# Rework of how the per-query negated score maxima reach the score matmul (PE transpose and masked DVE write in place of a diagonal-and-ones broadcast), with its semaphores and bank handovers

A Trainium2 kernel in raw Bass, reviewed for correctness before it was run.

## The reference

~~~python
import numpy as np
import jax
import jax.numpy as jnp
def _softmax(x, axis=-1):
    return jax.nn.softmax(x, axis=axis)
def _gelu(x):
    return jax.nn.gelu(x, approximate=True)
def _silu(x):
    return jax.nn.silu(x)
def _sigmoid(x):
    return jax.nn.sigmoid(x)
def _layernorm(x, axis=-1, eps=1e-05):
    m = jnp.mean(x, axis=axis, keepdims=True)
    v = jnp.var(x, axis=axis, keepdims=True)
    return (x - m) / jnp.sqrt(v + eps)
def _scatter_add(tgt, idx, src, axis=0):
    return tgt.at[idx].add(src)
def _segment_sum(src, seg, n):
    return jax.ops.segment_sum(src, seg, n)
kernel_name = 'mk_seq_preln_d1_jaxref_r8_87dfdf'
def setup_inputs(seed: int=0):
    np.random.seed(seed)
    _w = jnp.asarray
    def _L0_attn_setup():
        import jax, jax.numpy as jnp
        import numpy as np
        B, N, D = (4, 256, 128)
        H, HD = (16, 64)
        MAX_SEQ = 512
        INNER = H * HD
        def _rope_tables(n, head_dim):
            inv_freq = 1.0 / 10000.0 ** (jnp.arange(0, head_dim, 2, dtype=jnp.float32) / head_dim)
            pos = jnp.arange(n, dtype=jnp.float32)
            ang = pos[:, None] * inv_freq[None, :]
            return (jnp.sin(ang), jnp.cos(ang))
        key = jax.random.key(seed)
        ks = jax.random.split(key, 5)
        s = 0.02
        return {'x': jax.random.normal(ks[0], (B, N, D), dtype=jnp.float32), 'ln_gamma': jnp.ones((D,), jnp.float32), 'ln_beta': jnp.zeros((D,), jnp.float32), 'w_qkv': jax.random.normal(ks[1], (D, 3 * INNER), dtype=jnp.float32) * s, 'w_out': jax.random.normal(ks[2], (INNER, D), dtype=jnp.float32) * s, 'b_out': jnp.zeros((D,), jnp.float32)}
    _L0_attn_in = _L0_attn_setup()
    def _L0_ffn_setup():
        import jax, jax.numpy as jnp
        import numpy as np
        BLOCK = 16
        _GRID = jnp.array([0.0, 0.5, 1.0, 1.5, 2.0, 3.0, 4.0, 6.0], dtype=jnp.float32)
        _MID = jnp.array([0.25, 0.75, 1.25, 1.75, 2.5, 3.5, 5.0], dtype=jnp.float32)
        def fp4_quant_dequant(x):
            shape = x.shape
            xb = x.reshape(shape[:-1] + (shape[-1] // BLOCK, BLOCK))
            scale = jnp.max(jnp.abs(xb), axis=-1, keepdims=True) / 6.0
            scale = jnp.maximum(scale, jnp.float32(1e-12))
            xn = xb / scale
            idx = jnp.searchsorted(_MID, jnp.abs(xn))
            q = _GRID[idx] * jnp.sign(xn) * scale
            return q.reshape(shape)
        def fp4_linear(x, w):
            xq = fp4_quant_dequant(x)
            wq = fp4_quant_dequant(w)
            return jnp.einsum('bsk,nk->bsn', xq, wq)
        key = jax.random.key(seed)
        k1, k2, k3, k4 = jax.random.split(key, 4)
        H, I = (128, 352)
        x = jax.random.normal(k1, (4, 512, H), dtype=jnp.float32)
        w_gate = jax.random.normal(k2, (I, H), dtype=jnp.float32) * 0.02
        w_up = jax.random.normal(k3, (I, H), dtype=jnp.float32) * 0.02
        w_down = jax.random.normal(k4, (H, I), dtype=jnp.float32) * 0.02
        return {'x': x, 'w_gate': w_gate, 'w_up': w_up, 'w_down': w_down}
    _L0_ffn_in = _L0_ffn_setup()
    _d = {'L0_attn_x': _L0_attn_in['x'], 'L0_attn_ln_gamma': _L0_attn_in['ln_gamma'], 'L0_attn_ln_beta': _L0_attn_in['ln_beta'], 'L0_attn_w_qkv': _L0_attn_in['w_qkv'], 'L0_attn_w_out': _L0_attn_in['w_out'], 'L0_attn_b_out': _L0_attn_in['b_out'], 'L0_ffn_w_gate': _L0_ffn_in['w_gate'], 'L0_ffn_w_up': _L0_ffn_in['w_up'], 'L0_ffn_w_down': _L0_ffn_in['w_down']}
    _x0 = _d['L0_attn_x']
    _d['L0_attn_x'] = jax.random.normal(jax.random.fold_in(jax.random.key(seed), 1), (4, 1024, 128), dtype=_x0.dtype)
    del _x0
    return _d
def reference(L0_attn_x, L0_attn_ln_gamma, L0_attn_ln_beta, L0_attn_w_qkv, L0_attn_w_out, L0_attn_b_out, L0_ffn_w_gate, L0_ffn_w_up, L0_ffn_w_down):
    def _L0_attn_ref(x, ln_gamma, ln_beta, w_qkv, w_out, b_out):
        import jax, jax.numpy as jnp
        import numpy as np
        B, N, D = (4, 256, 128)
        H, HD = (16, 64)
        MAX_SEQ = 512
        INNER = H * HD
        def _rope_tables(n, head_dim):
            inv_freq = 1.0 / 10000.0 ** (jnp.arange(0, head_dim, 2, dtype=jnp.float32) / head_dim)
            pos = jnp.arange(n, dtype=jnp.float32)
            ang = pos[:, None] * inv_freq[None, :]
            return (jnp.sin(ang), jnp.cos(ang))
        b, n, d = x.shape
        mu = jnp.mean(x, axis=-1, keepdims=True)
        var = jnp.var(x, axis=-1, keepdims=True)
        xn = (x - mu) / jnp.sqrt(var + 1e-05) * ln_gamma + ln_beta
        qkv = xn @ w_qkv
        q, k, v = jnp.split(qkv, 3, axis=-1)
        def to_heads(t):
            return t.reshape(b, n, H, HD).transpose(0, 2, 1, 3)
        q, k, v = (to_heads(q), to_heads(k), to_heads(v))
        sin, cos = _rope_tables(n, HD)
        sin = sin[None, None]
        cos = cos[None, None]
        half = HD // 2
        def rotate(t):
            t1, t2 = (t[..., :half], t[..., half:])
            return jnp.concatenate([t1 * cos - t2 * sin, t2 * cos + t1 * sin], axis=-1)
        qr, kr = (rotate(q), rotate(k))
        scale = HD ** (-0.5)
        scores = jnp.einsum('bhid,bhjd->bhij', qr, kr) * scale
        probs = jax.nn.softmax(scores, axis=-1)
        out = jnp.einsum('bhij,bhjd->bhid', probs, v)
        out = out.transpose(0, 2, 1, 3).reshape(b, n, INNER)
        return out @ w_out + b_out
    def _L0_ffn_ref(x, w_gate, w_up, w_down):
        import jax, jax.numpy as jnp
        import numpy as np
        BLOCK = 16
        _GRID = jnp.array([0.0, 0.5, 1.0, 1.5, 2.0, 3.0, 4.0, 6.0], dtype=jnp.float32)
        _MID = jnp.array([0.25, 0.75, 1.25, 1.75, 2.5, 3.5, 5.0], dtype=jnp.float32)
        def fp4_quant_dequant(x):
            shape = x.shape
            xb = x.reshape(shape[:-1] + (shape[-1] // BLOCK, BLOCK))
            scale = jnp.max(jnp.abs(xb), axis=-1, keepdims=True) / 6.0
            scale = jnp.maximum(scale, jnp.float32(1e-12))
            xn = xb / scale
            idx = jnp.searchsorted(_MID, jnp.abs(xn))
            q = _GRID[idx] * jnp.sign(xn) * scale
            return q.reshape(shape)
        def fp4_linear(x, w):
            xq = fp4_quant_dequant(x)
            wq = fp4_quant_dequant(w)
            return jnp.einsum('bsk,nk->bsn', xq, wq)
        gate = fp4_linear(x, w_gate)
        y = fp4_linear(x, w_up)
        h = jax.nn.silu(gate) * y
        return fp4_linear(h, w_down)
    x = L0_attn_x
    x = x + _L0_attn_ref(_layernorm(x, axis=-1), L0_attn_ln_gamma, L0_attn_ln_beta, L0_attn_w_qkv, L0_attn_w_out, L0_attn_b_out)
    x = x + _L0_ffn_ref(_layernorm(x, axis=-1), L0_ffn_w_gate, L0_ffn_w_up, L0_ffn_w_down)
    return x
_drawn_inputs = setup_inputs
def setup_inputs(seed=0):
    import zlib
    import numpy as np
    out = dict(_drawn_inputs(seed))
    spreads = {'L0_attn_ln_gamma': (1.0, 0.6),
     'L0_attn_ln_beta': (0.0, 0.473),
     'L0_attn_b_out': (0.0, 0.1)}
    factors = {'L0_attn_w_qkv': 3.289,
     'L0_attn_w_out': 3.333,
     'L0_ffn_w_gate': 5.669,
     'L0_ffn_w_up': 5.512,
     'L0_ffn_w_down': 5.537}
    for name, (base, spread) in spreads.items():
        noise = np.random.default_rng([zlib.crc32(name.encode()), seed]).standard_normal(out[name].shape)
        drawn = base * np.exp(spread * noise) if base else spread * noise
        out[name] = jnp.asarray(drawn.astype(out[name].dtype))
    for name, factor in factors.items():
        out[name] = (out[name] * factor).astype(out[name].dtype)
    return out
~~~

## The kernel before

This version passed the check below.

Parts that the change does not touch are left out, as marked.

~~~python
from contextlib import ExitStack
import numpy as np
import concourse.bass as bass
from concourse import mybir
F32 = mybir.dt.float32
F32R = mybir.dt.float32r
I32 = mybir.dt.int32
ALU = mybir.AluOpType
ACT = mybir.ActivationFunctionType
AX = mybir.AxisListType
PART = 128
BATCH, TOKENS, D = 4, 1024, 128
HEADS, HD = 16, 64
INNER = HEADS * HD
FFN = 352
BLOCK = 16
EPS = 1e-5
SCALE = HD ** -0.5
TILES = BATCH * TOKENS // PART
TPB = TOKENS // PART
PPB = HEADS // 2
PAIRS = BATCH * PPB
JT = TOKENS // PART
CH = 512
RING = 4
KSL = [(0, 128), (128, 128), (256, FFN - 256)]
GT = 4
GROUPS = TILES // GT
ROUND_C = 1.5 * 2.0 ** 22
TIES_DOWN = 1.0 - 2.0 ** -22
EXPONENT = 0x7F800000
RSQRT_SEED = 0x5F3759DF
# ... lines 33 to 45 left out
def each(scale, blocks):
    return scale[:, 0:blocks].unsqueeze(2).broadcast_to([PART, blocks, BLOCK])
def block_program(nc, ctx, x_d, gamma_d, beta_d, wqkv_d, wout_d, bout_d, wg_d, wu_d, wd_d,
                  cos_d, sin_d, ident_d, sums_d, recips_d, out_d):
    def sb(name, shape, dt=F32):
        return ctx.enter_context(nc.sbuf_tensor(name, shape, dt))
    def sem(name):
        return ctx.enter_context(nc.semaphore(name))
    resid = sb("resid", [PART, TILES, D])
    xnT = sb("xnT", [PART, TILES * PART])
    cos = sb("cos", [PART, TOKENS])
    sin = sb("sin", [PART, TOKENS])
    ident = sb("ident", [PART, PART])
    ones_r = sb("ones_r", [PART, PART], F32R)
    ones = sb("ones", [PART, HD])
    gamma = sb("gamma", [PART, 1])
    beta = sb("beta", [PART, 1])
    bout = sb("bout", [PART, D])
    xbT = sb("xbT", [PART, 2, TOKENS])
    wqkv = sb("wqkv", [PART, 2, 3, PART])
    wout = sb("wout", [PART, D])
    kq = sb("kq", [PART, 4, TOKENS])
    raw, swp = [kq[:, 1], kq[:, 3]], [kq[:, 0], kq[:, 2]]
    stack1 = sb("stack1", [PART, 2, 2, 2, TOKENS], F32R)
    stack2 = sb("stack2", [PART, 2, 2, 2, TOKENS], F32R)
    v = sb("v", [PART, 2, JT, PART])
    negmax2 = sb("negmax2", [PART, 2, TPB, 2])
    negmax = sb("negmax", [PART, 2, TPB])
    diag = sb("diag", [PART, 2, 2, GT, PART], F32R)
    probs = sb("probs", [PART, RING, 2, TOKENS])
    psum_keys = sb("psum_keys", [PART, 2, TOKENS])
    oT = sb("oT", [PART, 2, TOKENS])
    rsum = sb("rsum", [PART, TOKENS])
    spread = sb("spread", [PART, 2 * TOKENS // PART])
    amax = sb("amax", [PART, 96])
    qrecip = sb("qrecip", [PART, 96])
    qscale = sb("qscale", [PART, 96])
    wgT = sb("wgT", [PART, FFN])
# ... lines 84 to 91 left out
    W_COLS = 6 * D + FFN
# ... lines 93 to 104 left out
    st = [ctx.enter_context(nc.psum_tensor(f"st{i}", [PART, CH], F32)) for i in range(4)]
    po = [ctx.enter_context(nc.psum_tensor(f"po{i}", [PART, CH], F32)) for i in range(2)]
    ms = [ctx.enter_context(nc.psum_tensor(f"ms{i}", [PART, CH], F32)) for i in range(2)]
    consts_in, x_in, ffw_in = sem("consts_in"), [sem(f"x{b}_in") for b in range(BATCH)], sem("ffw_in")
    step = sem("step")
    const_done, k2_ones = sem("const_done"), sem("k2_ones")
    bias_added = sem("bias_added")
    xn_done, xnT_ps, xnT_done = sem("xn_done"), sem("xnT_ps"), sem("xnT_done")
    wq_done, wT_ps, wT_done = sem("wq_done"), sem("wT_ps"), sem("wT_done")
    pair_in, wout_in = [sem("even_pair_in"), sem("odd_pair_in")], sem("wout_in")
    kq_ps, kq_raw, swap_in = sem("kq_ps"), sem("kq_raw"), [sem("swap_k_in"), sem("swap_q_in")]
    v_ps, v_ready = sem("v_ps"), sem("v_ready")
    rotated, hi_done = sem("rotated"), sem("hi_done")
    k_lo_done, q_lo_done = sem("k_lo_done"), sem("q_lo_done")
    stack1_in, stack2_in = [sem("stack1a_in"), sem("stack1b_in")], sem("stack2_in")
    max_ps, max_done = sem("max_ps"), sem("max_done")
    diag_done, nm_ps, negm_ready = sem("diag_done"), sem("nm_ps"), sem("negm_ready")
    st_ps, exp_done, pv_ps, key_sum = sem("st_ps"), sem("exp_done"), sem("pv_ps"), sem("key_sum")
    sum_ps, sum_copied, recip_done = sem("sum_ps"), sem("sum_copied"), sem("recip_done")
    sums_out, sums_in, recips_out, recips_in = (sem(n) for n in ("sums_out", "sums_in", "recips_out", "recips_in"))
    o_copied = sem("o_copied")
    norm_done, op_ps, acc_done = sem("norm_done"), sem("op_ps"), sem("acc_done")
    w_val_done, y_own_done = sem("w_val_done"), sem("y_own_done")
    y_val_done, yq_done, yT_ps, yT_done = sem("y_val_done"), sem("yq_done"), sem("yT_ps"), sem("yT_done")
    h_own_done = sem("h_own_done")
    y_staged, gu_ps, tanh_done, h_done = sem("y_staged"), sem("gu_ps"), sem("tanh_done"), sem("h_done")
    h_val_done, hq_done, hT_ps, hT_done = sem("h_val_done"), sem("hq_done"), sem("hT_ps"), sem("hT_done")
    down_ps, y_done, stored, pool_step = sem("down_ps"), sem("y_done"), sem("stored"), sem("pool_step")
    LOOP_FROM, LOOP_TO = 2, PAIRS // 2 - 1
    UNITS = (
        ("V0", "V1", "O0", "O1", "M0", ""),
        ("M1", "M2", "M3", "K0", "K1", "M4"),
        ("M5", "S0", "S1", "M6", "M7", "M8"),
        ("M9", "K2", "K3", "M10", "M11", "M12"),
        ("M13", "M14", "M15", "M16", "", "M17"),
        ("", "B0", "B1", "M18", "M19", "M20"),
        ("M21", "M22", "M23", "M24", "M25", "M26"),
        ("M27", "M28", "", "M29", "M30", "M31"))
    STEPS_OF_BANK = ((0,), (1, 2), (3,), (4, 5))
    HI_AT = [(4, 1), (5, 3)]
    BEFORE = tuple((P, P % 2) for P in range(-2, 2 * LOOP_FROM))
    AFTER = tuple((P, P % 2) for P in range(2 * LOOP_TO, PAIRS + 2))
    OWN = 4
    def over_pairs(engine, pair, after={}):
        for P, par in BEFORE:
# ... lines 150 to 173 left out
    def _(sp):
# ... lines 175 to 180 left out
        for tile, src in ((ident, ident_d), (cos, cos_d), (sin, sin_d)):
            sp.dma_start(tile[:, :], src).then_inc(consts_in, 16)
        wait(sp, const_done, 1)
        for m, w in enumerate((wg_d, wu_d)):
            for c, (k0, kn) in enumerate(KSL):
# ... lines 186 to 188 left out
        def load_pair(X, xpar, before):
            batch_at = address(sp, ((X // PPB) % BATCH) * TOKENS)
            w_at = address(sp, (X % PPB) * PART)
            wait(sp, v_ps, 2 * before + 2)
            sp.dma_start(xbT[:, xpar, :], xnT[:, bass.ds(batch_at, TOKENS)]).then_inc(pair_in[xpar], 16)
            sp.dma_start(wqkv[:, xpar, :, :],
                         wqkv_d.rearrange("d (s c) -> d s c", s=3)[:, :, bass.ds(w_at, PART)])\
# ... lines 196 to 201 left out
        def pair(P, par):
            has_p, has_n, has_l, has_f, has_g = parts(P)
            N, L, F, npar = P + 1, P + 2, P - 1, 1 - par
            if has_n:
                waits(sp, (k_lo_done, N + 1), (q_lo_done, N + 1), (st_ps, 32 * P))
                for a in range(2):
                    head = kq[HD * a:HD * a + HD]
                    for rows, slots in ((slice(0, HD), slice(0, 4, 2)), (slice(HD, PART), slice(1, 3))):
                        sp.dma_start(stack1[rows, npar, a].bitcast(F32), head[:, slots]).then_inc(stack1_in[a], 16)
                for a in range(2):
                    head = kq[HD * a:HD * a + HD]
                    sp.dma_start(stack2[0:HD, npar, a].bitcast(F32), head[:, 0:4:3]).then_inc(stack2_in, 16)
            if has_l and not (isinstance(P, int) and P + 3 >= PAIRS):
                load_pair(P + 3, npar, N)
            if has_f:
                wo_at = address(sp, (F % PPB) * PART)
                wait(sp, op_ps, 2 * F)
                sp.dma_start(wout[:, :], wout_d[bass.ds(wo_at, PART), :]).then_inc(wout_in, 16)
            if has_l:
                swap_halves(L, 0)
            if has_f:
                wait(sp, sum_copied, 2 * F + 2)
                sp.dma_start(sums_d, rsum[0:PART:HD, :]).then_inc(sums_out, 16)
                wait(sp, sums_out, 16 * F + 16)
                sp.dma_start(spread[:, :], sums_d.rearrange("a (p j) -> (a p) j", j=16)).then_inc(sums_in, 16)
# ... lines 227 to 238 left out
        with sp.Fori(0, GROUPS) as g:
            tile_at = address(sp, g * GT)
            sp.wait_ge(y_done, g + 1)
            sp.dma_start(out_d[bass.ds(tile_at, GT), :, :].rearrange("t p d -> p t d"),
                         resid[:, bass.ds(tile_at, GT), :]).then_inc(stored, 16)
        sp.wait_ge(stored, 16 * GROUPS)
    @block.gpsimd
    def _(pool):
        nc.gpsimd.memset(ones[:, :], 1.0)
        nc.gpsimd.memset(ones_r[:, :].bitcast(F32), 1.0)
        nc.gpsimd.memset(w_raw[:, :], 0.0).then_inc(const_done, 1)
        pool.wait_ge(const_done, 1)
        nc.gpsimd.memset(stack2[HD:PART, :, :, 0].bitcast(F32), 0.0).then_inc(const_done, 1)
        pool.wait_ge(const_done, 2)
        nc.gpsimd.memset(stack2[HD:HD + 1, :, :, 0].bitcast(F32), 1.0).then_inc(k2_ones, 1)
        pool.wait_ge(k2_ones, 1)
        adds = 2 * (JT - 1)
        LO_AT = 3
        def add_tile(P, jt):
            wait(pool, exp_done, 32 * P + 4 * jt + 4)
            if jt == 1:
                wait(pool, sum_ps, 2 * P)
            for a in range(2):
                first = probs[:, 0, a, :] if jt == 1 else psum_keys[:, a, :]
                if jt > 1:
                    pool.wait_ge(key_sum, adds * P + 2 * (jt - 2) + a + 1)
                nc.gpsimd.tensor_tensor(psum_keys[:, a, :], first, probs[:, jt % RING, a, :], ALU.add)\
                  .then_inc(key_sum, 1)
        def pair(P, par):
            has_p, has_n, has_l, has_f, has_g = parts(P)
            for jt in range(1, JT):
                if has_p:
                    add_tile(P, jt)
                if has_l and jt == LO_AT:
                    wait(pool, hi_done, 2 * (P + 2) + 1)
                    nc.gpsimd.tensor_tensor(raw[0], raw[0], swp[0], ALU.subtract).then_inc(k_lo_done, 1)
        STEPS = 2
        def round_and_scale(val, exp, scale, blocks, step):
            b3 = val.rearrange("p (b k) -> p b k", k=BLOCK)
            nc.gpsimd.tensor_tensor(val, val, exp, ALU.add).then_inc(pool_step, 1)
            pool.wait_ge(pool_step, step + 1)
            nc.gpsimd.tensor_tensor(val, val, exp, ALU.subtract).then_inc(pool_step, 1)
            pool.wait_ge(pool_step, step + 2)
            return nc.gpsimd.tensor_tensor(b3, b3, each(scale, blocks),
                                           ALU.mult)
        def weights_and_bias():
            pool.wait_ge(w_val_done, 1)
            round_and_scale(w_quant[:, 0:W_COLS], w_work[:, 0:W_COLS], qscale, W_COLS // BLOCK, 0).then_inc(wq_done, 1)
            pool.wait_ge(consts_in, 96)
            pool.wait_ge(xn_done, TILES)
            with pool.Fori(0, BATCH) as b:
                t = resid[:, bass.ds(b * TPB, TPB), :]
# ... lines 291 to 293 left out
        for g in range(OWN, GROUPS):
            pool.wait_ge(y_val_done, g - OWN + 1)
            round_and_scale(y_val[g], y_exp[g % 2], q_scale[g % 2], CH // BLOCK, STEPS * (g - OWN + 1))\
                .then_inc(yq_done, 1)
        def quantise_h(g, q):
            wait(pool, h_val_done, g + 1)
            round_and_scale(h_all[q], h_exp[q], q_scale[q], GT * FFN // BLOCK, STEPS * (g + GROUPS - OWN + 1))\
                .then_inc(hq_done, 1)
# ... lines 302 to 306 left out
    def _(act):
        act.wait_ge(consts_in, 96)
        def copy_xnT(b):
            for c in range(2):
                act.wait_ge(xnT_ps, 2 * b + c + 1)
                nc.scalar.activation(xnT[:, b * TOKENS + c * CH:b * TOKENS + (c + 1) * CH], ms[c][:, :], ACT.Identity,
                                     bias=beta[:, 0:1], scale=gamma[:, 0:1]).then_inc(xnT_done, 1)
# ... lines 314 to 317 left out
        def ffn_weights():
            for m, wT in enumerate((wgT, wuT)):
                act.wait_ge(wT_ps, m + 1)
                nc.scalar.activation(wT[:, :], st[m][:, 0:FFN], ACT.Copy).then_inc(wT_done, 1)
            act.wait_ge(wT_ps, 3)
            nc.scalar.activation(wdT[:, 0:2, :].rearrange("p c d -> p (c d)"), st[2][:, 0:2 * D], ACT.Copy)\
              .then_inc(wT_done, 1)
            kn = KSL[2][1]
            nc.scalar.activation(wdT[0:kn, 2, :], st[2][0:kn, 2 * D:3 * D], ACT.Copy).then_inc(wT_done, 1)
        def exp(P, par, jt, g):
            a, c = g // 2, g % 2
            wait(act, st_ps, 32 * P + 4 * jt + g + 1)
            if g == 0:
                wait(act, pv_ps, JT * P + jt - RING + 1)
                if jt >= RING:
                    wait(act, key_sum, 14 * P + 2 * max(jt - RING, 1))
                else:
                    wait(act, key_sum, 14 * (P - 1) + 2 * (jt + RING))
            nc.scalar.activation(probs[:, jt % RING, a, bass.ts(c, CH)], st[g][:, :], ACT.Exp,
                                 scale=SCALE).then_inc(exp_done, 1)
        def kq_evac(L, u):
            s, c = u // 2, u % 2
            wait(act, kq_ps, 4 * L + u + 1)
            if u == 0:
                for semaphore in (*stack1_in, stack2_in):
                    wait(act, semaphore, 32 * L)
            nc.scalar.activation(raw[s][:, bass.ts(c, CH)], ms[u % 2][:, :], ACT.Copy).then_inc(kq_raw, 1)
        def v_evac(N, npar, h):
            wait(act, v_ps, 2 * N + h + 1)
            if h == 0:
                wait(act, pv_ps, JT * (N - 1))
            nc.scalar.activation(v[:, npar, 4 * h:4 * h + 4, :],
                                 ms[h][:, :].rearrange("p (t d) -> p t d", t=4), ACT.Copy).then_inc(v_ready, 1)
        def hi(N, s):
            wait(act, rotated, 2 * N + s + 1)
            nc.scalar.activation(swp[s].bitcast(F32R), raw[s], ACT.Copy).then_inc(hi_done, 1)
        def sum_copy(F, c):
            wait(act, sum_ps, 2 * F + c + 1)
            wait(act, norm_done, 2 * (F - 1) + c + 1)
            nc.scalar.activation(rsum[:, bass.ts(c, CH)], ms[c][:, :], ACT.Copy).then_inc(sum_copied, 1)
        def negm_copy(N, npar, u):
            a, c = u // 2, u % 2
            wait(act, nm_ps, 4 * N + u + 1)
            if u == 0:
                wait(act, st_ps, 32 * (N - 1))
            nc.scalar.activation(stack2[HD:PART, npar, a, 1, bass.ts(c, CH)], ms[u % 2][HD:PART, :],
                                 ACT.Copy).then_inc(negm_ready, 1)
        def pair(P, par):
            has_p, has_n, has_l, has_f, has_g = parts(P)
            N, L, F, npar = P + 1, P + 2, P - 1, 1 - par
            if has_f:
                for c in range(2):
                    wait(act, pv_ps, JT * (F + 1))
                    if c == 0:
                        wait(act, op_ps, 2 * F - 2)
                    nc.scalar.activation(oT[:, npar, bass.ts(c, CH)], po[c][:, :], ACT.Copy).then_inc(o_copied, 1)
            for jt in range(JT):
                for g in range(4):
                    if has_p:
                        exp(P, par, jt, g)
                    for unit in (UNITS[jt][i] for i in STEPS_OF_BANK[g]):
                        kind, u = unit[:1], int(unit[1:] or 0)
                        if kind == "V" and has_n:
                            v_evac(N, npar, u)
                        if kind == "S" and has_f:
                            sum_copy(F, u)
                        if kind == "K" and has_l:
                            kq_evac(L, u)
                        if kind == "B" and has_n:
                            negm_copy(N, npar, u)
                    if has_l and (jt, g) in HI_AT:
                        hi(L, HI_AT.index((jt, g)))
            if has_n:
                negm_copy(N, npar, 2)
                negm_copy(N, npar, 3)
        def copy_yT(groups):
            act.wait_ge(pair_in[0], 32 * (PAIRS // 2 + 1))
            for g in groups:
                act.wait_ge(yT_ps, g + 1)
                nc.scalar.activation(yT[:, g * CH:(g + 1) * CH], ms[g % 2][:, :], ACT.Copy).then_inc(yT_done, 1)
        over_pairs(act, pair, {-2: other_batches, -1: ffn_weights, PAIRS: lambda: copy_yT(range(4)),
                               PAIRS + 1: lambda: copy_yT(range(4, 6))})
        def stage_y(g, q):
            waits(act, (yT_done, g + 1), (gu_ps, GT * (g - 1)))
            nc.scalar.activation(y_now[q], yT[:, bass.ds(g * CH, CH)], ACT.Copy).then_inc(y_staged, 1)
        def gate_tanh(g, q, tiles):
            for t in tiles:
                wait(act, gu_ps, GT * g + t + 1)
                nc.scalar.activation(tanh_all[q][:, t * FFN:(t + 1) * FFN], st[2 * (t % 2)][:, 0:FFN], ACT.Tanh,
                                     scale=0.5).then_inc(tanh_done, 1)
        def copy_hT(g):
            kn = KSL[2][1]
            for t in range(GT):
                wait(act, hT_ps, GT * g + t + 1)
                at = t * 3 * PART
                nc.scalar.activation(hT[:, at:at + 2 * PART], po[t % 2][:, 0:2 * PART], ACT.Copy)
                nc.scalar.activation(hT[0:kn, at + 2 * PART:at + 3 * PART], po[t % 2][0:kn, 2 * PART:3 * PART],
                                     ACT.Copy).then_inc(hT_done, 1)
        def group(g, q):
            gate_tanh(g, q, (2, 3))
# ... lines 418 to 427 left out
    def _(dve):
        chain = [0, None]
        def link(ins):
            ins.then_inc(step, 1)
            chain[0] += 1
            dve.wait_ge(step, chain[0] if chain[1] is None else chain[1] + chain[0])
        def rsqrt(y, t, a):
            link(nc.vector.tensor_scalar(y.bitcast(I32), t.bitcast(I32), 1, None, ALU.logical_shift_right))
# ... lines 436 to 485 left out
        def normalise_x(first, last):
            mean, rstd = ln_attention[1], ln_attention[6]
            for t in range(first, last):
                nc.vector.tensor_scalar(xn[:, t, :], resid[:, t, :], mean[:, t:t + 1], rstd[:, t:t + 1],
                                        ALU.subtract, ALU.mult).then_inc(xn_done, 1)
        normalise_x(0, TPB)
        for b in range(1, BATCH):
# ... lines 493 to 502 left out
        def mark(ins):
            ins.then_inc(step, 1)
            chain[0] += 1
            return chain[0] if chain[1] is None else chain[1] + chain[0]
        def row_maxima(N, a, units):
            for u in units:
                t, half = (u % 16) // 2, u % 2
                dve.wait_ge(max_ps, 32 * N + u + 1)
                nc.vector.tensor_reduce(negmax2[:, a, t, half:half + 1], ms[u % 2][:, :], AX.X, ALU.max,
                                        negate=True).then_inc(max_done, 1)
        def diagonals(N, a):
            dve.wait_ge(max_done, 32 * N + 16 * a + 16)
            link(nc.vector.tensor_tensor(negmax[:, a, :], negmax2[:, a, :, 0], negmax2[:, a, :, 1], ALU.min))
            for c in range(2):
                wait(dve, nm_ps, 4 * N + 2 * a + c - 3)
                nc.vector.tensor_tensor(diag[:, a, c, :, :],
                                        ident[:, :].unsqueeze(1).broadcast_to([PART, GT, PART]),
                                        negmax[:, a, 4 * c:4 * c + 4].unsqueeze(2).broadcast_to([PART, GT, PART]),
                                        ALU.mult).then_inc(diag_done, 1)
        def pair(P, par):
            has_p, has_n, has_l, has_f, has_g = parts(P)
            N, L, F, G = P + 1, P + 2, P - 1, P - 2
            def maxima(first, last):
                if has_n:
                    row_maxima(N, first // 16, range(first, last + 1))
            def rope_cos(s):
                if has_l:
                    dve.wait_ge(swap_in[s], 64 * L + 64)
                    return mark(nc.vector.tensor_tensor(raw[s], raw[s], cos[:, :], ALU.mult))
            def rope_sin(s):
                if has_l:
                    return mark(nc.vector.tensor_tensor(swp[s], swp[s], sin[:, :], ALU.mult))
            def rope_add(s, products):
                if has_l:
# ... lines 537 to 546 left out
            def normalise(c):
                if has_g:
# ... lines 549 to 551 left out
                    o = oT[:, par, bass.ts(c, CH)]
                    nc.vector.tensor_tensor(o, o, rsum[:, bass.ts(c, CH)], ALU.mult).then_inc(norm_done, 1)
            def accumulate(h):
                if has_g:
# ... lines 556 to 566 left out
            rope_cos(0)
            maxima(6, 8)
            products = rope_sin(0)
            maxima(9, 9)
            rope_add(0, products)
            maxima(10, 10)
            reciprocals()
            maxima(11, 15)
            if has_n:
                diagonals(N, 0)
            maxima(16, 17)
            rope_cos(1)
            products = rope_sin(1)
            maxima(18, 22)
            rope_add(1, products)
            maxima(23, 26)
            if has_l:
                dve.wait_ge(hi_done, 2 * L + 2)
                nc.vector.tensor_tensor(raw[1], raw[1], swp[1], ALU.subtract).then_inc(q_lo_done, 1)
            maxima(27, 31)
            if has_n:
                diagonals(N, 1)
        def quantise_y(g):
            mean, rstd = ln_ffn[1], ln_ffn[6]
            val, exp, scale = y_val[g], y_exp[g % 2], q_scale[g % 2]
            if g >= OWN + 2:
                dve.wait_ge(yq_done, g - OWN - 1)
            for t in range(GT):
                j = g * GT + t
                last = mark(nc.vector.tensor_scalar(val[:, t * D:(t + 1) * D], resid[:, j, :], mean[:, j:j + 1],
                                                    rstd[:, j:j + 1], ALU.subtract, ALU.mult))
            dve.wait_ge(step, last)
            link(values_and_exponents(val, val, exp, scale, CH // BLOCK))
            if g >= OWN:
                rounding_constants(exp).then_inc(y_val_done, 1)
                return
            link(rounding_constants(exp))
            round_and_scale(val, exp, scale, CH // BLOCK).then_inc(y_own_done, 1)
            dve.wait_ge(y_own_done, g + 1)
        LAST = (BATCH - 1) * TPB
# ... lines 607 to 613 left out
            dve.wait_ge(acc_done, 2 * PAIRS)
            tile_statistics(ln_ffn, LAST, TILES)
            mean_and_rstd(ln_ffn, LAST, TILES, False)
            for g in range(LAST // GT, GROUPS):
                quantise_y(g)
        after = {-2: quantise_weights, -1: lambda: dve.wait_ge(wT_ps, 3),
                 1: lambda: dve.wait_ge(bias_added, BATCH),
                 PAIRS - 1: lambda: first_batches_inputs(0, 2),
                 PAIRS: lambda: first_batches_inputs(5, LAST // GT), PAIRS + 1: last_batch}
        STEPS = 6
        for P, par in BEFORE:
            pair(P, par)
            if P in after:
                after[P]()
        base = chain[0]
        with dve.Fori(LOOP_FROM, LOOP_TO) as i:
            chain[0], chain[1] = base, (i - LOOP_FROM) * (2 * STEPS)
            pair(2 * i, 0)
            pair(2 * i + 1, 1)
        assert chain[0] - base == 2 * STEPS
        chain[0], chain[1] = base + (LOOP_TO - LOOP_FROM) * 2 * STEPS, None
        for P, par in AFTER:
            pair(P, par)
# ... lines 637 to 653 left out
        def gated(g, q):
            wait(dve, hT_ps, GT * (g - 1))
            for t in range(GT):
# ... lines 657 to 661 left out
                link(nc.vector.scalar_tensor_tensor(h, e, 1.0, gate[:, 0:FFN], ALU.add, ALU.mult))
                nc.vector.scalar_tensor_tensor(h, h, 0.5, up[:, 0:FFN], ALU.mult, ALU.mult).then_inc(h_done, 1)
            wait(dve, h_done, GT * g + GT)
            if isinstance(g, int):
# ... lines 666 to 681 left out
    def _(pe):
        mm = nc.tensor.matmul
        pe.wait_ge(consts_in, 96)
        pe.wait_ge(const_done, 1)
        pe.wait_ge(k2_ones, 1)
        def transpose_xn(b):
            for c in range(2):
                pe.wait_ge(xn_done, TPB * b + 4 * c + 4)
                if b == 1:
                    pe.wait_ge(kq_raw, 3 + c)
# ... lines 692 to 702 left out
        def ffn_weights():
            pe.wait_ge(wq_done, 1)
            for m in range(2):
                for c, (k0, kn) in enumerate(KSL):
                    last = nc.tensor.transpose(st[m][:, k0:k0 + kn], w_quant[0:kn, (3 * m + c) * D:(3 * m + c + 1) * D],
                                               ident[0:kn, 0:kn])
                last.then_inc(wT_ps, 1)
            for c, (k0, kn) in enumerate(KSL):
                last = nc.tensor.transpose(st[2][0:kn, c * D:(c + 1) * D], w_quant[:, 6 * D + k0:6 * D + k0 + kn],
                                           ident[:, :])
            last.then_inc(wT_ps, 1)
            pe.wait_ge(wT_done, 4)
        def scores(P, par, jt, g):
            a, c = g // 2, g % 2
            if jt == 0:
                if g == 0:
                    wait(pe, stack2_in, 32 * (P + 1))
                wait(pe, negm_ready, 4 * P + g + 1)
            wait(pe, exp_done, 32 * P + 4 * jt + g - 3)
            mm(st[g][:, :], stack1[:, par, a, 0, bass.ts(jt, PART)], stack1[:, par, a, 1, bass.ts(c, CH)],
               start=True, stop=False)
            mm(st[g][:, :], stack2[:, par, a, 0, bass.ts(jt, PART)], stack2[:, par, a, 1, bass.ts(c, CH)],
               start=False, stop=True)\
                .then_inc(st_ps, 1)
        def times_v(P, par, jt, c):
            if c == 0:
                wait(pe, exp_done, 32 * P + 4 * jt + 4)
            if jt == 0 and c == 0:
                wait(pe, v_ready, 2 * P + 2)
                wait(pe, o_copied, 2 * P)
            for a in range(2):
                last = mm(po[c][HD * a:HD * a + HD, :], v[:, par, jt, HD * a:HD * a + HD],
                          probs[:, jt % RING, a, bass.ts(c, CH)], start=(jt == 0), stop=(jt == JT - 1))
            if c == 1:
                last.then_inc(pv_ps, 1)
        def project_v(P, npar, h):
            N = P + 1
            if isinstance(N, int) and N == 0:
                wait(pe, xnT_done, 2 * BATCH - 1 + h)
            wait(pe, negm_ready, 4 * P + 3 + h)
            if h == 0:
                wait(pe, pair_in[npar], 32 * (N // 2 + 1))
            for t in range(4):
                last = mm(ms[h][:, t * PART:(t + 1) * PART], xbT[:, npar, bass.ts(4 * h + t, PART)],
                          wqkv[:, npar, 2, :], start=True, stop=True)
            last.then_inc(v_ps, 1)
        def max_scores(P, npar, u):
            has_p, has_n, has_l, has_f, has_g = parts(P)
            N, L, F, G = P + 1, P + 2, P - 1, P - 2
            a, t, half = u // 16, (u % 16) // 2, u % 2
            if u in (0, 1) and has_g:
                wait(pe, acc_done, 2 * G + half + 1)
            elif u in (0, 1):
                wait(pe, v_ready, 2 * N + half + 1)
            elif u in (4, 5) and has_l:
                wait(pe, kq_raw, 4 * L + half + 1)
            elif u in (6, 7) and has_f:
                wait(pe, sum_copied, 2 * F + half + 1)
            elif u in (10, 11) and has_l:
                wait(pe, kq_raw, 4 * L + half + 3)
            elif u in (18, 19):
                wait(pe, negm_ready, 4 * N + half + 1)
            else:
                wait(pe, max_done, 32 * N + u - 1)
            if u % 16 == 0:
                wait(pe, stack1_in[a], 32 * (N + 1))
            mm(ms[half][:, :], stack1[:, npar, a, 1, bass.ts(t, PART)], stack1[:, npar, a, 0, bass.ts(half, CH)],
               start=True, stop=True).then_inc(max_ps, 1)
        def project_kq(P, par, u):
            has_p, has_n, has_l, has_f, has_g = parts(P)
            L = P + 2
            s, c = u // 2, u % 2
            if has_n:
                wait(pe, max_done, 32 * (P + 1) + (3, 9)[s] + c)
            elif u >= 2:
                wait(pe, kq_raw, 4 * L + u - 1)
# ... lines 779 to 782 left out
        def softmax_sums(P, c):
            has_p, has_n, has_l, has_f, has_g = parts(P)
            F = P - 1
            if has_n:
                wait(pe, max_done, 32 * (P + 1) + 5 + c)
            else:
                wait(pe, acc_done, 2 * (P - 2) + c + 1)
            if c == 0:
                pe.wait_ge(key_sum, 14 * (F + 1))
            for a in range(2):
                last = mm(ms[c][HD * a:HD * a + HD, :], ones[:, :], psum_keys[:, a, bass.ts(c, CH)],
                          start=True, stop=True)
            last.then_inc(sum_ps, 1)
        def output_projection(P, par, h):
            has_p, has_n, has_l, has_f, has_g = parts(P)
            G = P - 2
            if has_n:
                wait(pe, v_ready, 2 * (P + 1) + h + 1)
            elif has_p:
                wait(pe, negm_ready, 4 * P + 3 + h)
            elif P == PAIRS:
                wait(pe, sum_copied, 2 * G + h + 1)
            else:
                wait(pe, yT_done, 3 + h)
            if h == 0:
                wait(pe, norm_done, 2 * G + 2)
                wait(pe, wout_in, 16 * (G + 1))
            for t in range(4):
                last = mm(ms[h][:, t * D:(t + 1) * D], oT[:, par, bass.ts(4 * h + t, PART)], wout[:, :],
                          start=True, stop=True)
            last.then_inc(op_ps, 1)
        def max_broadcast(N, u):
            a, c = u // 2, u % 2
            pe.wait_ge(max_done, 32 * N + (17, 31)[a] + c)
            pe.wait_ge(diag_done, 4 * N + u + 1)
            mm(ms[c][:, :], ones_r[:, :], diag[:, a, c, :, :].rearrange("p t q -> p (t q)"), start=True, stop=True)\
                .then_inc(nm_ps, 1)
        def pair(P, par):
            has_p, has_n, has_l, has_f, has_g = parts(P)
            N, npar = P + 1, 1 - par
            def in_turn(unit):
                kind, u = unit[:1], int(unit[1:] or 0)
                if kind == "V" and has_n:
                    project_v(P, npar, u)
                if kind == "M" and has_n:
                    max_scores(P, npar, u)
                if kind == "S" and has_f:
                    softmax_sums(P, u)
                if kind == "K" and has_l:
                    project_kq(P, par, u)
                if kind == "B" and has_n:
                    max_broadcast(N, u)
                if kind == "O" and has_g:
                    output_projection(P, par, u)
            for jt in range(JT):
                for c in range(2):
                    for g in (2 * c, 2 * c + 1):
                        if has_p:
                            scores(P, par, jt, g)
                        in_turn(UNITS[jt][3 * c + g % 2])
                    if has_p and jt > 0:
                        times_v(P, par, jt - 1, c)
                    in_turn(UNITS[jt][3 * c + 2])
            for c in range(2):
                if has_p:
                    times_v(P, par, JT - 1, c)
            for c in range(2):
                if has_n:
                    max_broadcast(N, 2 + c)
        def transpose_y(groups):
            for g in groups:
                q = g % 2
                if g < OWN:
                    pe.wait_ge(y_own_done, g + 1)
                else:
                    pe.wait_ge(yq_done, g - OWN + 1)
                if g < 2:
                    pe.wait_ge(sum_copied, 2 * PAIRS - 1 + q)
                elif g in (4, 5):
                    pe.wait_ge(acc_done, 2 * PAIRS - 1 + q)
                else:
# ... lines 864 to 912 left out
_INS = ['L0_attn_x', 'L0_attn_ln_gamma', 'L0_attn_ln_beta', 'L0_attn_w_qkv', 'L0_attn_w_out',
# ... lines 914 to 919 left out
def kernel(**inputs):
# ... lines 921 to 926 left out
    for name in _INS:
        a = _np.ascontiguousarray(inputs[name])
        arrays[f"in_{name}_dram"] = a
        args.append(nc.dram_tensor(f"in_{name}_dram", a.shape, _mybir.dt.from_np(a.dtype), kind="ExternalInput").ap())
    cos, sin = rope_tables()
    for name, a in (("cos", cos), ("sin", sin), ("ident", _np.eye(PART, dtype=_np.float32))):
        arrays[f"in_{name}_dram"] = _np.ascontiguousarray(a)
        args.append(nc.dram_tensor(f"in_{name}_dram", a.shape, _mybir.dt.float32, kind="ExternalInput").ap())
    for name in ("sums", "recips"):
        args.append(nc.dram_tensor(name, (2, TOKENS), _mybir.dt.float32, kind="Internal").ap())
    out = nc.dram_tensor("out_0_dram", (TILES, PART, D), _mybir.dt.float32, kind="ExternalOutput").ap()
# ... lines 938 to 942 left out
~~~

## The change

The softmax shift of each query must enter the score accumulation as extra contraction rows of `stack2`. The earlier version built diagonal matrices on DVE, broadcast them with four ones-matmuls per pair and copied the result with ScalarE. This version puts the eight per-tile maxima in columns 64 to 71 of `maxcol`, transposes them once per head into rows 64 to 71 of `ms[0]`, and lets DVE spread them over the 1024 query columns masked by an 8x8 block of `ident`. With ones in the same eight key rows, the second score matmul contracts over 72 rows and adds exactly one maximum per query, with less PE, ScalarE and SBUF work.

~~~diff
--- before.py
+++ after.py
@@ -55,9 +55,8 @@
     xnT = sb("xnT", [PART, TILES * PART])
     cos = sb("cos", [PART, TOKENS])
     sin = sb("sin", [PART, TOKENS])
     ident = sb("ident", [PART, PART])
-    ones_r = sb("ones_r", [PART, PART], F32R)
     ones = sb("ones", [PART, HD])
     gamma = sb("gamma", [PART, 1])
     beta = sb("beta", [PART, 1])
     bout = sb("bout", [PART, D])
@@ -69,10 +68,9 @@
     stack1 = sb("stack1", [PART, 2, 2, 2, TOKENS], F32R)
     stack2 = sb("stack2", [PART, 2, 2, 2, TOKENS], F32R)
     v = sb("v", [PART, 2, JT, PART])
     negmax2 = sb("negmax2", [PART, 2, TPB, 2])
-    negmax = sb("negmax", [PART, 2, TPB])
-    diag = sb("diag", [PART, 2, 2, GT, PART], F32R)
+    maxcol = sb("maxcol", [PART, 2, HD + TPB])
     probs = sb("probs", [PART, RING, 2, TOKENS])
     psum_keys = sb("psum_keys", [PART, 2, TOKENS])
     oT = sb("oT", [PART, 2, TOKENS])
     rsum = sb("rsum", [PART, TOKENS])
@@ -117,9 +115,9 @@
     rotated, hi_done = sem("rotated"), sem("hi_done")
     k_lo_done, q_lo_done = sem("k_lo_done"), sem("q_lo_done")
     stack1_in, stack2_in = [sem("stack1a_in"), sem("stack1b_in")], sem("stack2_in")
     max_ps, max_done = sem("max_ps"), sem("max_done")
-    diag_done, nm_ps, negm_ready = sem("diag_done"), sem("nm_ps"), sem("negm_ready")
+    maxcol_done, maxrow_ps, negm_ready = sem("maxcol_done"), sem("maxrow_ps"), sem("negm_ready")
     st_ps, exp_done, pv_ps, key_sum = sem("st_ps"), sem("exp_done"), sem("pv_ps"), sem("key_sum")
     sum_ps, sum_copied, recip_done = sem("sum_ps"), sem("sum_copied"), sem("recip_done")
     sums_out, sums_in, recips_out, recips_in = (sem(n) for n in ("sums_out", "sums_in", "recips_out", "recips_in"))
     o_copied = sem("o_copied")
@@ -136,9 +134,9 @@
         ("M1", "M2", "M3", "K0", "K1", "M4"),
         ("M5", "S0", "S1", "M6", "M7", "M8"),
         ("M9", "K2", "K3", "M10", "M11", "M12"),
         ("M13", "M14", "M15", "M16", "", "M17"),
-        ("", "B0", "B1", "M18", "M19", "M20"),
+        ("", "B0", "", "M18", "M19", "M20"),
         ("M21", "M22", "M23", "M24", "M25", "M26"),
         ("M27", "M28", "", "M29", "M30", "M31"))
     STEPS_OF_BANK = ((0,), (1, 2), (3,), (4, 5))
     HI_AT = [(4, 1), (5, 3)]
@@ -244,14 +242,12 @@
         sp.wait_ge(stored, 16 * GROUPS)
     @block.gpsimd
     def _(pool):
         nc.gpsimd.memset(ones[:, :], 1.0)
-        nc.gpsimd.memset(ones_r[:, :].bitcast(F32), 1.0)
+        nc.gpsimd.memset(maxcol[:, :, :], 0.0)
         nc.gpsimd.memset(w_raw[:, :], 0.0).then_inc(const_done, 1)
+        nc.gpsimd.memset(stack2[HD:HD + TPB, :, :, 0].bitcast(F32), 1.0).then_inc(k2_ones, 1)
         pool.wait_ge(const_done, 1)
-        nc.gpsimd.memset(stack2[HD:PART, :, :, 0].bitcast(F32), 0.0).then_inc(const_done, 1)
-        pool.wait_ge(const_done, 2)
-        nc.gpsimd.memset(stack2[HD:HD + 1, :, :, 0].bitcast(F32), 1.0).then_inc(k2_ones, 1)
         pool.wait_ge(k2_ones, 1)
         adds = 2 * (JT - 1)
         LO_AT = 3
         def add_tile(P, jt):
@@ -354,15 +350,8 @@
         def sum_copy(F, c):
             wait(act, sum_ps, 2 * F + c + 1)
             wait(act, norm_done, 2 * (F - 1) + c + 1)
             nc.scalar.activation(rsum[:, bass.ts(c, CH)], ms[c][:, :], ACT.Copy).then_inc(sum_copied, 1)
-        def negm_copy(N, npar, u):
-            a, c = u // 2, u % 2
-            wait(act, nm_ps, 4 * N + u + 1)
-            if u == 0:
-                wait(act, st_ps, 32 * (N - 1))
-            nc.scalar.activation(stack2[HD:PART, npar, a, 1, bass.ts(c, CH)], ms[u % 2][HD:PART, :],
-                                 ACT.Copy).then_inc(negm_ready, 1)
         def pair(P, par):
             has_p, has_n, has_l, has_f, has_g = parts(P)
             N, L, F, npar = P + 1, P + 2, P - 1, 1 - par
             if has_f:
@@ -382,15 +371,10 @@
                         if kind == "S" and has_f:
                             sum_copy(F, u)
                         if kind == "K" and has_l:
                             kq_evac(L, u)
-                        if kind == "B" and has_n:
-                            negm_copy(N, npar, u)
                     if has_l and (jt, g) in HI_AT:
                         hi(L, HI_AT.index((jt, g)))
-            if has_n:
-                negm_copy(N, npar, 2)
-                negm_copy(N, npar, 3)
         def copy_yT(groups):
             act.wait_ge(pair_in[0], 32 * (PAIRS // 2 + 1))
             for g in groups:
                 act.wait_ge(yT_ps, g + 1)
@@ -509,20 +493,24 @@
                 t, half = (u % 16) // 2, u % 2
                 dve.wait_ge(max_ps, 32 * N + u + 1)
                 nc.vector.tensor_reduce(negmax2[:, a, t, half:half + 1], ms[u % 2][:, :], AX.X, ALU.max,
                                         negate=True).then_inc(max_done, 1)
-        def diagonals(N, a):
+        def max_columns(N, a):
             dve.wait_ge(max_done, 32 * N + 16 * a + 16)
-            link(nc.vector.tensor_tensor(negmax[:, a, :], negmax2[:, a, :, 0], negmax2[:, a, :, 1], ALU.min))
-            for c in range(2):
-                wait(dve, nm_ps, 4 * N + 2 * a + c - 3)
-                nc.vector.tensor_tensor(diag[:, a, c, :, :],
-                                        ident[:, :].unsqueeze(1).broadcast_to([PART, GT, PART]),
-                                        negmax[:, a, 4 * c:4 * c + 4].unsqueeze(2).broadcast_to([PART, GT, PART]),
-                                        ALU.mult).then_inc(diag_done, 1)
+            wait(dve, maxrow_ps, 2 * N + a - 1)
+            nc.vector.tensor_tensor(maxcol[:, a, HD:HD + TPB], negmax2[:, a, :, 0], negmax2[:, a, :, 1], ALU.min)\
+              .then_inc(maxcol_done, 1)
+        def max_rows(N, npar, a):
+            dve.wait_ge(maxrow_ps, 2 * N + a + 1)
+            wait(dve, st_ps, 32 * (N - 1))
+            rows = slice(HD, HD + TPB)
+            nc.vector.tensor_tensor(stack2[rows, npar, a, 1, :].rearrange("p (t q) -> p t q", t=TPB),
+                                    ms[0][rows, 0:PART].unsqueeze(1).broadcast_to([TPB, TPB, PART]),
+                                    ident[rows, HD:HD + TPB].unsqueeze(2).broadcast_to([TPB, TPB, PART]),
+                                    ALU.mult).then_inc(negm_ready, 1)
         def pair(P, par):
             has_p, has_n, has_l, has_f, has_g = parts(P)
-            N, L, F, G = P + 1, P + 2, P - 1, P - 2
+            N, L, F, G, npar = P + 1, P + 2, P - 1, P - 2, 1 - par
             def maxima(first, last):
                 if has_n:
                     row_maxima(N, first // 16, range(first, last + 1))
             def rope_cos(s):
@@ -572,10 +560,12 @@
             maxima(10, 10)
             reciprocals()
             maxima(11, 15)
             if has_n:
-                diagonals(N, 0)
+                max_columns(N, 0)
             maxima(16, 17)
+            if has_n:
+                max_rows(N, npar, 0)
             rope_cos(1)
             products = rope_sin(1)
             maxima(18, 22)
             rope_add(1, products)
@@ -584,9 +574,10 @@
                 dve.wait_ge(hi_done, 2 * L + 2)
                 nc.vector.tensor_tensor(raw[1], raw[1], swp[1], ALU.subtract).then_inc(q_lo_done, 1)
             maxima(27, 31)
             if has_n:
-                diagonals(N, 1)
+                max_columns(N, 1)
+                max_rows(N, npar, 1)
         def quantise_y(g):
             mean, rstd = ln_ffn[1], ln_ffn[6]
             val, exp, scale = y_val[g], y_exp[g % 2], q_scale[g % 2]
             if g >= OWN + 2:
@@ -619,9 +610,9 @@
         after = {-2: quantise_weights, -1: lambda: dve.wait_ge(wT_ps, 3),
                  1: lambda: dve.wait_ge(bias_added, BATCH),
                  PAIRS - 1: lambda: first_batches_inputs(0, 2),
                  PAIRS: lambda: first_batches_inputs(5, LAST // GT), PAIRS + 1: last_batch}
-        STEPS = 6
+        STEPS = 4
         for P, par in BEFORE:
             pair(P, par)
             if P in after:
                 after[P]()
@@ -716,13 +707,14 @@
             a, c = g // 2, g % 2
             if jt == 0:
                 if g == 0:
                     wait(pe, stack2_in, 32 * (P + 1))
-                wait(pe, negm_ready, 4 * P + g + 1)
+                wait(pe, negm_ready, 2 * P + a + 1)
             wait(pe, exp_done, 32 * P + 4 * jt + g - 3)
             mm(st[g][:, :], stack1[:, par, a, 0, bass.ts(jt, PART)], stack1[:, par, a, 1, bass.ts(c, CH)],
                start=True, stop=False)
-            mm(st[g][:, :], stack2[:, par, a, 0, bass.ts(jt, PART)], stack2[:, par, a, 1, bass.ts(c, CH)],
+            mm(st[g][:, :], stack2[0:HD + TPB, par, a, 0, bass.ts(jt, PART)],
+               stack2[0:HD + TPB, par, a, 1, bass.ts(c, CH)],
                start=False, stop=True)\
                 .then_inc(st_ps, 1)
         def times_v(P, par, jt, c):
             if c == 0:
@@ -734,13 +726,18 @@
                 last = mm(po[c][HD * a:HD * a + HD, :], v[:, par, jt, HD * a:HD * a + HD],
                           probs[:, jt % RING, a, bass.ts(c, CH)], start=(jt == 0), stop=(jt == JT - 1))
             if c == 1:
                 last.then_inc(pv_ps, 1)
+        def free_bank(P, h):
+            if h == 0:
+                wait(pe, negm_ready, 2 * P + 2)
+            else:
+                wait(pe, max_done, 32 * P + 32)
         def project_v(P, npar, h):
             N = P + 1
             if isinstance(N, int) and N == 0:
                 wait(pe, xnT_done, 2 * BATCH - 1 + h)
-            wait(pe, negm_ready, 4 * P + 3 + h)
+            free_bank(P, h)
             if h == 0:
                 wait(pe, pair_in[npar], 32 * (N // 2 + 1))
             for t in range(4):
                 last = mm(ms[h][:, t * PART:(t + 1) * PART], xbT[:, npar, bass.ts(4 * h + t, PART)],
@@ -759,10 +756,10 @@
             elif u in (6, 7) and has_f:
                 wait(pe, sum_copied, 2 * F + half + 1)
             elif u in (10, 11) and has_l:
                 wait(pe, kq_raw, 4 * L + half + 3)
-            elif u in (18, 19):
-                wait(pe, negm_ready, 4 * N + half + 1)
+            elif u == 18:
+                wait(pe, negm_ready, 2 * N + 1)
             else:
                 wait(pe, max_done, 32 * N + u - 1)
             if u % 16 == 0:
                 wait(pe, stack1_in[a], 32 * (N + 1))
@@ -798,9 +795,9 @@
             G = P - 2
             if has_n:
                 wait(pe, v_ready, 2 * (P + 1) + h + 1)
             elif has_p:
-                wait(pe, negm_ready, 4 * P + 3 + h)
+                free_bank(P, h)
             elif P == PAIRS:
                 wait(pe, sum_copied, 2 * G + h + 1)
             else:
                 wait(pe, yT_done, 3 + h)
@@ -810,14 +807,12 @@
             for t in range(4):
                 last = mm(ms[h][:, t * D:(t + 1) * D], oT[:, par, bass.ts(4 * h + t, PART)], wout[:, :],
                           start=True, stop=True)
             last.then_inc(op_ps, 1)
-        def max_broadcast(N, u):
-            a, c = u // 2, u % 2
-            pe.wait_ge(max_done, 32 * N + (17, 31)[a] + c)
-            pe.wait_ge(diag_done, 4 * N + u + 1)
-            mm(ms[c][:, :], ones_r[:, :], diag[:, a, c, :, :].rearrange("p t q -> p (t q)"), start=True, stop=True)\
-                .then_inc(nm_ps, 1)
+        def max_transpose(N, a):
+            pe.wait_ge(max_done, 32 * N + (17, 31)[a])
+            pe.wait_ge(maxcol_done, 2 * N + a + 1)
+            nc.tensor.transpose(ms[0][0:HD + TPB, 0:PART], maxcol[:, a, :], ident[:, :]).then_inc(maxrow_ps, 1)
         def pair(P, par):
             has_p, has_n, has_l, has_f, has_g = parts(P)
             N, npar = P + 1, 1 - par
             def in_turn(unit):
@@ -830,9 +825,9 @@
                     softmax_sums(P, u)
                 if kind == "K" and has_l:
                     project_kq(P, par, u)
                 if kind == "B" and has_n:
-                    max_broadcast(N, u)
+                    max_transpose(N, u)
                 if kind == "O" and has_g:
                     output_projection(P, par, u)
             for jt in range(JT):
                 for c in range(2):
@@ -845,11 +840,10 @@
                     in_turn(UNITS[jt][3 * c + 2])
             for c in range(2):
                 if has_p:
                     times_v(P, par, JT - 1, c)
-            for c in range(2):
-                if has_n:
-                    max_broadcast(N, 2 + c)
+            if has_n:
+                max_transpose(N, 1)
         def transpose_y(groups):
             for g in groups:
                 q = g % 2
                 if g < OWN:
~~~

## The check

The check is the build for the chip, then a run in the instruction-level simulator with its race detector on. The run must end, and the outputs must be finite and agree with the reference within bounds. The ways it can end:

A. it passes
B. a data race: two accesses to the same memory (SBUF, PSUM or DRAM) that nothing orders, a PSUM bank conflict among them
C. a semaphore race: a wait that different increments can meet, or an increment or clear that is not ordered with a wait and can change what the wait sees
D. deadlock or hang: instructions wait on each other for ever, whether the build finds the cycle, the simulator stops, or the run times out
E. NaN or inf turns up in an output or on the way
F. wrong values: finite, but they differ from the reference by more than the check allows
G. a read of memory that was never written or still holds another tile's data, or an access out of bounds
H. the build refuses the kernel: no space, an operand or instruction that the hardware rules do not allow, or a check of the builder such as low-precision accumulation
I. the chip stops the program with an error

## The review, before the run

**Algebra.** After the transpose, `ms[0][64+r, q]` holds the negated maximum of query q in tile r. `max_rows` writes `negmax[r,q] * ident[64+r, 64+t]` at row 64+r, column (t,q), which is zero unless r = t. The key rows `stack2[HD:HD + TPB, :, :, 0]` are 1.0, so summing eight rows gives the right maximum. F32R rounding of the shift is the same for all keys of a query, so softmax cancels it.

**Bank `ms[0]` around B0 (least trusted place).** M16 is the 17th reduction of the pair. The transpose waits `max_done >= 32N+17`, so M16 has been read. DVE reads the bank after `maxrow_ps >= 2N+1`. M18, the next writer, waits `negm_ready >= 2N+1`, which `max_rows(N,0)` raises. For head 1 the transpose waits 32N+31 (M30). The next pair's V0, or O0 at the last pair, waits `negm_ready >= 2P+2` through `free_bank`.

**Bank `ms[1]`.** It no longer carries a broadcast. M19 takes the general branch, 32N+18, which is M17's reduction. V1 or O1 waits 32P+32, which is M31's.

**`maxcol`.** Pool zeroes it before the `w_raw` memset that raises `const_done`; PE waits on that, and DVE follows PE through `max_ps`. DVE overwrites head a only after `maxrow_ps >= 2N+a-1`, the previous pair's transpose. PE reads after `maxcol_done >= 2N+a+1`. All 72 columns are written.

**`negmax2`.** `max_columns` is no longer linked on `step`, but `max_rows` waits on a transpose that itself waited `maxcol_done`. The next pair's reductions therefore cannot overtake the read.

**`stack2` rows 64–71.** The query slot's last reader is pair N-2; DVE waits `st_ps >= 32(N-1)`. Scores wait `2P+a+1` for each g at jt = 0. Key ones are covered by PE's `k2_ones` wait. The DMA touches rows 0–63 only. Rows 72–127 are not read, since both operands are sliced to 72.

**Counts.** Per pair there are two increments each of `maxcol_done`, `maxrow_ps` and `negm_ready`. At N = 0 the conditional waits are -1, 0 and -32, and `free_bank(-1)` gives 0; the old code passed `wait` similar values. `step` loses two links per pair, 6 to 4, and `STEPS = 4` matches the loop's assert. The visible waits on `const_done` need only 1.

**Deadlock.** DVE now stalls at the end of a pair until PE has finished its last `times_v`. PE's tail needs ACT's exps, maxima 31 and `max_columns(N,1)`, all issued before that stall. ACT's `hi(L,1)` at (5,3) needs M22; the scores before M22 need exps only through (5,1). M18 needs `max_rows(N,0)`, which needs only B0. There is no cycle.

**Lost ScalarE ordering.** PE used to learn through `negm_ready` that ACT had ended the pair. The visible users of `st`, `probs`, `v`, `oT`, `rsum` and `kq` wait directly on semaphores such as `exp_done`, `pv_ps`, `key_sum`, `o_copied`, `norm_done` or `stack*_in`.

**Operand rules.** The F32 transpose from [128,72] to [72,128] has the form of the existing 96-row one. All operands of `max_rows` start at partition 64, with one PSUM input, within the one-input limit in the Trainium skill, "PSUM — Partial Sum Buffer". DVE wrote F32R from F32 inputs before, in `diag`. Later matmuls into `ms[0]` restart with `start=True`. A 72-row F32R contraction is new; 96-row slices are already used elsewhere, as in the weight transposes.

**Remaining doubt.** Unshown lines could still use a removed name or lean on the old ScalarE order.

Chances: A 86%, B 4%, C 1%, D 3%, E 1%, F 2%, G 1%, H 2%, I 0%.
Forecast: A.

## The result

The version failed with a data race.

~~~text
RaceCondition: Serialization hazard (Pool instruction with Q7 core 4 writing SBUF partitions 64-79 then Pool instruction with Q7 core 0 writing SBUF partitions 64-79): the earlier instruction is Pool instruction #7 and engine Pool is only synchronized with Pool instructions through #4 when the current instruction issues; two Q7 cores both reading, or both writing, the same 16 SBUF partitions at the same time can corrupt data and hang the Pool engine (seen on trn2 hardware). Make the Pool engine wait for the earlier instruction's completion before it issues the current one.
Earlier instruction:
I-467 :  PL Memset out=[dt.float32@probs_set:[[8192, 128], [1, 2048]]] mode=Const constant=0  update:S[const_done]++1
Current instruction:
I-468 :  PL Memset out=[dt.float32@stack2_set+524288:[[8192, 8], [2048, 4], [1, 1024]]] mode=Const constant=1065353216  update:S[k2_ones]++1
~~~

## The repair

A later version passed the same check. Against the failing version:

~~~diff
--- before.py
+++ after.py
@@ -239,20 +239,20 @@
             sp.wait_ge(y_done, g + 1)
             sp.dma_start(out_d[bass.ds(tile_at, GT), :, :].rearrange("t p d -> p t d"),
                          resid[:, bass.ds(tile_at, GT), :]).then_inc(stored, 16)
         sp.wait_ge(stored, 16 * GROUPS)
     @block.gpsimd
     def _(pool):
         nc.gpsimd.memset(ones[:, :], 1.0)
         nc.gpsimd.memset(maxcol[:, :, :], 0.0)
         nc.gpsimd.memset(w_raw[:, :], 0.0).then_inc(const_done, 1)
+        pool.wait_ge(const_done, 1)
         nc.gpsimd.memset(stack2[HD:HD + TPB, :, :, 0].bitcast(F32), 1.0).then_inc(k2_ones, 1)
-        pool.wait_ge(const_done, 1)
         pool.wait_ge(k2_ones, 1)
         adds = 2 * (JT - 1)
         LO_AT = 3
         def add_tile(P, jt):
             wait(pool, exp_done, 32 * P + 4 * jt + 4)
             if jt == 1:
                 wait(pool, sum_ps, 2 * P)
             for a in range(2):
                 first = probs[:, 0, a, :] if jt == 1 else psum_keys[:, a, :]
~~~

## Why

**The fault.** It lies in four consecutive lines of the Pool program, and it concerns Pool against itself:

- `nc.gpsimd.memset(maxcol[:, :, :], 0.0)`
- `nc.gpsimd.memset(w_raw[:, :], 0.0).then_inc(const_done, 1)`
- `nc.gpsimd.memset(stack2[HD:HD + TPB, :, :, 0].bitcast(F32), 1.0).then_inc(k2_ones, 1)`
- `pool.wait_ge(const_done, 1)`

The wait on `const_done` stands after the `stack2` memset, so nothing holds that memset back until the `w_raw` memset has completed.

**Matching the message.** I-467 writes 128 partitions of 2048 elements with constant 0 and updates `const_done`. It is the `w_raw` memset, and its operand shows that `w_raw` lies in the memory of `probs`, whose row is RING * 2 * TOKENS = 8192 elements.

I-468 starts at offset 524288 = 64 * 8192, covers 8 partitions of 4 x 1024 elements, and writes 1065353216, the bits of 1.0. It updates `k2_ones`, so it is the memset of `stack2` rows 64 to 71.

**Why it counts as a race.** The two memsets write different tensors, so no byte is shared. The conflict is over the Q7 cores. In the 128-partition memset, core 4 writes partitions 64-79. In the memset that starts at partition 64, the message assigns the same block to core 0. This fits cores counted from an instruction's start partition, which is an inference from the message.

The Trainium skill, "GPSIMD Engine Reference", says that consecutive Pool instructions are no barrier between Q7 cores. Core 0 can finish its share of I-467 and begin I-468 while core 4 is still writing I-467. The checker sees the earlier instruction as #7, while Pool is synchronized only through #4.

**What the change took away.** The earlier version had `pool.wait_ge(const_done, 1)` directly after the `w_raw` memset and `pool.wait_ge(const_done, 2)` before the ones row. Each memset starting at partition 64 thus followed a wait on the memset before it. The change dropped the zero memset with its wait, reasonably, since rows 72 to 127 are no longer read. It also put the remaining `stack2` memset above the wait that was left.

**The repair.** One line moves: `pool.wait_ge(const_done, 1)` now comes before the `stack2` memset. Pool then waits for completion of I-467 before it issues I-468, so no two cores write block 64-79 together. This is a cure and not a silencing, because it adds the completion wait that the message asks for. It cannot close a cycle, since `const_done` is raised by the `w_raw` memset, ahead of the wait.

The first three memsets need no wait among themselves. All start at partition 0 and cover all 128 partitions, so each block stays with one core, and the repaired version passed with them unseparated.

The transpose, `max_columns`, `max_rows`, the handovers of `ms[0]`, the 72-row contraction and `STEPS = 4` have nothing to do with the failure. The repair leaves them unchanged and passes.

**Not settled.** The message does not show which instructions carry numbers 4 to 6. It reports only one pair; the same move also puts the completion wait between the two earlier memsets and the `stack2` memset. That no hazard remains after the move follows from the repaired run alone.

## On a chip

It can fail there: the tool's message says that two Q7 cores writing the same 16 partitions at once can corrupt data and hang the Pool engine, and marks this as seen on trn2 hardware. The Trainium skill, "GPSIMD Engine Reference", supports the missing order between cores but measures stale reads, not this write-write case. This kernel was not run on a chip.

## The review in hindsight

The review followed the Pool memsets only to their consumers on other engines: "Pool zeroes it before the `w_raw` memset that raises `const_done`; PE waits on that" and "Key ones are covered by PE's `k2_ones` wait." Both are true. What is missing is the step after them: the review does not ask whether the Pool memsets are ordered among themselves. "The visible waits on `const_done` need only 1" counted the value of the wait but not its place.

The diff showed the place. The added `stack2[HD:HD + TPB, ...]` memset stands above `pool.wait_ge(const_done, 1)`, while the earlier version had a wait before every memset that starts at `HD`. Asking what that first wait protected could have led to Pool itself. The GPSIMD material already warned that in-order issue is no barrier between cores. It gives partitions 16k to 16k+15 to core k and does not state that a memset starting at partition 64 is served from core 0, so the write-write conflict and its core pair came only with the message. That `w_raw` lies in `probs` could not be seen either.

The rest of the trace, on the algebra, `ms[0]`, `ms[1]`, `maxcol`, `stack2`, the counts and deadlock, was not contradicted: the repaired version passed with all of it unchanged. B was given 4%.

## What to carry to other kernels

When a change removes or moves a wait between two Pool instructions, check Pool against Pool, even if they touch different tensors. If the two start at different partitions, different Q7 cores may serve the same 16 partitions, and where both read or both write them, Pool has to wait for the earlier one's completion before it issues the later one. A wait whose data dependency is not obvious should be explained before anything is moved above it.
